# A change to a kernel

A Trainium2 kernel in raw Bass. Each change is traced through the code before it is run; then its result is given, and at the end why.

## The inputs

From the reference program:

~~~python
kernel_name = 'mk_gnn_preln_d2_gnn_r8_ef33e6'
~~~

The reference program's inputs, by name, type and shape:

~~~text
x: float32 [6250, 128]
src: int32 [206250]
dst: int32 [206250]
edge_weight: float32 [206250]
L0_gnn_W1: float32 [128, 128]
L0_gnn_b1: float32 [128]
L0_gnn_W2: float32 [128, 1]
L0_gnn_b2: float32 [1]
L0_gnn_W4: float32 [128, 128]
L0_gnn_b4: float32 [128]
L1_gnn_W1: float32 [128, 128]
L1_gnn_b1: float32 [128]
L1_gnn_gamma1: float32 [128]
L1_gnn_beta1: float32 [128]
L1_gnn_W2: float32 [128, 128]
L1_gnn_b2: float32 [128]
L1_gnn_gamma2: float32 [128]
L1_gnn_beta2: float32 [128]
~~~

## The kernel

This version passes the check below. Parts that the changes do not touch are left out, as marked.

~~~python
from contextlib import ExitStack
from functools import partial
import concourse.bass as bass
from concourse import mybir
F32, BF16, I32 = mybir.dt.float32, mybir.dt.bfloat16, mybir.dt.int32
ALU = mybir.AluOpType
ACT = mybir.ActivationFunctionType
AX = mybir.AxisListType
N = 6250
F = 128
E = 206250
P = 128
EPS = 1e-5
K = 8
GE = K * P
NG = -(-E // GE)
# ... lines 17 to 19 left out
NGP = NG + 2
EP = NGP * GE
GPP = 2
GROWS = NGP // GPP
U = 2
KU = K // U
TB = 4
NB = -(-(N + P) // (TB * P))
NT = NB * TB
NP = NT * P
# ... lines 30 to 38 stand in the diff
def ds(start, size):
    return bass.ds(start, size)
def build_program(nc, x, src, dst, ew, c, out):
    table0 = nc.dram_tensor("table0", (NP, 2 * F), F32).ap()
    pwin_d = nc.dram_tensor("pwin_d", (NP, 3 * F), BF16).ap()
    table1 = nc.dram_tensor("table1", (NODE_TILES * P, F), F32).ap()
    table2 = nc.dram_tensor("table2", (NODE_TILES * P, F), F32).ap()
    sums0 = nc.dram_tensor("sums0", (NP, AW), F32).ap()
    sums1 = nc.dram_tensor("sums1", (NP, F), F32).ap()
    sums2 = nc.dram_tensor("sums2", (NP, F), F32).ap()
# ... lines 49 to 54 stand in the diff
            return ctx.enter_context(nc.sbuf_tensor(name, shape, dt))
        def pb(name, shape, dt=F32):
            return ctx.enter_context(nc.psum_tensor(name, shape, dt))
        def sem(name):
            return ctx.enter_context(nc.semaphore(name))
        X = sb("X", [P, NT, F])
        A = sb("A", [P, NT, AW])
        H = sb("H", [P, NT, F])
        Q = sb("Q", [P, NT, F])
        G = sb("G", [P, NT, F])
        mv = sb("mv", [P, NT, 2])
        rstd = sb("rstd", [P, NT])
# ... lines 67 to 86 stand in the diff
        b2col = sb("b2col", [P, 1])
# ... lines 88 to 99 stand in the diff
        var = sb("var", [P, TB, 2])
        sdev = sb("sdev", [P, TB, 2])
        inv = sb("inv", [P, TB, 2])
# ... lines 103 to 110 stand in the diff
        eww = [sb(f"eww{b}", [P, K]) for b in range(2)]
        pwin = [sb(f"pwin{b}", [P, 3 * F], BF16) for b in range(2)]
        rows = [sb(f"rows{u}", [P, KU, 2 * F]) for u in range(2 * U)]
        ohT = [sb(f"ohT{b}", [P, K, P], BF16) for b in range(2)]
        oh = [sb(f"oh{b}", [P, K, P]) for b in range(2)]
        eqm = sb("eqm", [P, K, P])
        shift = [sb(f"shift{b}", [P, P]) for b in range(2)]
        diff = sb("diff", [P, KU, F])
        gated = sb("gated", [P, KU, F])
# ... lines 120 to 131 stand in the diff
        g_ew = eww[0][:, 0:1]
        g_dstf = eww[0][:, 1:2]
        g_cnt = eww[0][:, 2:3]
        g_dup = eww[0][:, 3:4]
        g_z = eww[0][:, 4:5]
        g_row = eqm[:, 0, :].bitcast(I32)
        g_eq = oh[0][:, 0, :]
        g_low = oh[0][:, 1, :]
        g_from = rows[0][:, 0, :]
        g_to = rows[1][:, 0, :]
# ... lines 142 to 165 stand in the diff
        zeroed = sem("zeroed")
        tables_ready = [sem(f"tables_ready{n}") for n in range(3)]
        pass_done = [sem(f"pass_done{n}") for n in range(3)]
        out_stored = sem("out_stored")
        def node_sems(tag, names):
# ... lines 171 to 182 stand in the diff
            s = {name: [sem(f"{name}{n}_{b}") for b in range(2)] for name in pairs.split()}
            s["rows_ready"] = [sem(f"rows_ready{n}_{u}") for u in range(2 * U)]
            s["rows_used"] = [sem(f"rows_used{n}_{u}") for u in range(2 * U)]
            if n == 0:
                s["gated"], s["sig"] = sem("gated0"), sem("sig0")
                s["g_z"], s["g_w"] = s["gated"], s["sig"]
# ... lines 189 to 195 left out
        sums = [sums0, sums1, sums2]
        widths = [AW, F, F]
        def blk(t, i):
            return t[:, ds(i * TB, TB), :]
        def per_node(t, i):
            return t[:, ds(i * TB, TB)].unsqueeze(2).broadcast_to([P, TB, F])
        def per_feature(v):
            return v[:, :].unsqueeze(1).broadcast_to([P, TB, F])
        def rows_of(t, i):
            return t[ds(i * (TB * P), TB * P), :].rearrange("(t p) f -> p t f", p=P)
        def by_group(t):
            return t.rearrange("r (g e) -> r g e", g=GPP)
        def tile_of(t, i, q):
            return t[:, ds(i * TB + q, 1), 0:F].rearrange("p a f -> p (a f)")
        def all_rows(t):
            return t.rearrange("(t p) f -> p t f", p=P)
        def wait_apart(e, *waits):
            for semaphore, value in waits:
                e.wait_ge(semaphore, value)
            e.sem_inc(passed, 1)
        def is_windowed(e):
            e.wait_ge(flag_ready, 1)
# ... lines 218 to 220 left out
        def in_quads(e, pair, tile_steps):
# ... lines 222 to 227 left out
            with e.Fori(0, LAG) as q:
                quad(q, {})
            with e.Fori(LAG, QUADS) as q:
                quad(q, tile_steps)
            with e.Fori(NIT - 1, NIT) as i:
                pair(i, True, lambda u: None)
        def first_node(e, g):
            return e.value_load(first_i[:, ds(g, 1)], min_val=0, max_val=N)
        block = ctx.enter_context(nc.Block())
# ... lines 237 to 269 stand in the diff
                sp.dma_start(idx[b][:, :], src[ds(g * GE, GE)].rearrange("(p j) -> p j", j=K)).then_inc(s["idx_ready"][b], 16)
            def load_rel(n, s, g, b):
                part = lambda a: a[ds(g * GE, GE)]
                if n == 0:
                    sp.dma_start(relr[b][:, :], part(relr_d).partition_broadcast(P)).then_inc(s["rel_ready"][b], 16)
                sp.dma_start(relp[b][:, :], part(relp_d).rearrange("(p j) -> p j", j=K)).then_inc(s["rel_ready"][b], 16)
                sp.dma_start(eww[b][:, :], part(ew).rearrange("(p j) -> p j", j=K)).then_inc(s["rel_ready"][b], 16)
            def load_pwin(s, first, b):
                sp.dma_start(pwin[b][:, :], pwin_d[ds(first, P), :]).then_inc(s["pwin_ready"][b], 16)
# ... lines 279 to 315 left out
            with sp.If(windowed):
                for n in range(3):
# ... lines 318 to 349 left out
                    rows_out(n, EARLY - 1, 1, EARLY - 1)
                    for b in range(2):
                        sp.wait_ge(s["stored"][b], 16 * (NIT + 1))
                    sums_in(n, EARLY, LATE, EARLY)
# ... lines 354 to 359 stand in the diff
                        sp.wait_ge(s["g_free"], k + 1)
                        part = lambda a: a[ds(k * P, P)].rearrange("(p a) -> p a", a=1)
                        sp.dma_start(g_src, part(src)).then_inc(s["g_nodes"], 16)
                        sp.dma_start(g_dst, part(dst)).then_inc(s["g_nodes"], 16)
                        sp.dma_start(g_ew, part(ew)).then_inc(s["g_edges"], 16)
                        sp.dma_start(g_row, dst[ds(k * P, P)].partition_broadcast(P)).then_inc(s["g_edges"], 16)
                    sp.wait_ge(pass_done[n], 1)
                    with sp.Fori(0, NB - 1) as k:
                        sums_in(n, k * TB, TB, k)
                        rows_out(n, k * TB, TB, k)
                    sums_in(n, (NB - 1) * TB, TB, NB - 1)
                    last_rows_out(n, (NB - 1) * TB, NB - 1)
                    if n < 2:
                        sp.wait_ge(nodes[n + 1]["row_stored"], 16 * NB)
                        sp.sem_inc(tables_ready[n + 1], 1)
                sp.wait_ge(out_stored, 16 * NB)
        @block.gpsimd
        def _(pool):
            small_ok = dict(allow_small_or_imprecise_dtypes=True)
            pool.iota(iota_row[:, :], pattern=[[1, P]], base=0, channel_multiplier=0, **small_ok).then_inc(iotas, 1)
# ... lines 380 to 398 stand in the diff
                width = 2 * F if n == 0 else F
                pool.wait_ge(tables_ready[n], 1)
                with pool.If(windowed):
                    with pool.Fori(0, NIT) as i:
# ... lines 403 to 411 left out
                with pool.Else():
                    with pool.Fori(0, NCH) as k:
# ... lines 414 to 421 left out
                        pool.indirect_dma_start(
                            out=g_acc[:, 0:widths[n]], out_offset=None, in_=sums[n],
                            in_offset=bass.IndirectOffsetOnAxis(ap=g_dst, axis=0)).then_inc(s["g_sums"], 16)
                        wait_apart(pool, (s["g_new"], k + 1))
                        pool.indirect_dma_start(
                            out=sums[n], out_offset=bass.IndirectOffsetOnAxis(ap=g_put, axis=0),
                            in_=g_new[:, 0:widths[n]], in_offset=None,
                            bounds_check=NP - 1, oob_is_err=False).then_inc(s["g_put"], 16)
                        wait_apart(pool, (s["g_put"], (k + 1) * 16))
                        pool.sem_inc(s["g_free"], 1)
                    pool.sem_inc(pass_done[n], 1)
# ... lines 433 to 440 stand in the diff
            act.dma_start(b2col[:, :], c["L0_gnn_b2"].partition_broadcast(P)).then_inc(ld_const, 16)
# ... lines 442 to 463 stand in the diff
                c = 2 if n == 0 else 1
                act.activation(sdev[:, 0:m, 0:c], var[:, 0:m, 0:c], ACT.Sqrt).then_inc(s["sd_ready"], 1)
            def relu(n, t, m, k):
                s = nodes[n + 1]
                act.wait_ge(s["normed"], k + 2)
                if n == 0:
                    for q in range(m):
                        done = act.activation(stage[:, q, :], tile_at(X, t, q), ACT.Relu, bias=nmrb[:, q:q + 1],
                                              scale=inv[:, q, 0:1])
                else:
                    done = act.activation(stage[:, 0:m, :], gated[:, 0:m, :], ACT.Relu)
                done.then_inc(s["stage_ready"], 1)
            def turned_rows(n, t, m, k):
                s = nodes[n + 1]
                act.wait_ge(s["tr_done"], k + 1)
                act.activation(hT[:, 0:m, :], psT[:, 0:m, :], ACT.Copy).then_inc(s["hT_ready"], 1)
            def act_pass(n, tile_steps):
                s = passes[n]
                w = widths[n]
                for b in range(2):
                    act.sem_inc(s["stored"][b], 16)
                if n == 0:
                    for u in range(2 * U):
                        act.sem_inc(s["rows_used"][u], 1)
                    act.sem_inc(s["sig"], 2)
                def gate_rows(i, b, h):
# ... lines 490 to 497 left out
                    for j in range(KU):
                        jj = h * KU + j
                        done = act.activation(V[b][:, jj, 0:F], rows[u][:, j, F:2 * F], ACT.Copy,
                                              scale=V[b][:, jj, C_W:C_W + 1])
                    done.then_inc(s["rows_used"][u], 1)
                def store_window(i, b):
# ... lines 504 to 510 left out
                    act.dma_start(sums[n][ds(first, P), :], R[b][:, 0:w]).then_inc(s["stored"][b], 16)
# ... lines 512 to 531 left out
                    act.preload_act_table(ACT.Sigmoid)
                    gate_rows(0, 0, 0)
                    gate_rows(0, 0, 1)
# ... lines 535 to 541 stand in the diff
                    for at, step in steps.items():
                        step(n, EARLY, LATE, EARLY)
                for b in range(2):
                    act.wait_ge(passes[2]["stored"][b], 16 * (NIT + 1))
            with act.Else():
                for n in range(3):
                    s = passes[n]
                    if n == 0:
                        with act.Fori(0, NCH) as k:
                            act.wait_ge(s["g_z"], k + 1)
                            act.activation(g_v[:, C_W:C_W + 1], g_z, ACT.Sigmoid, bias=b2col[:, 0:1]).then_inc(s["g_w"], 1)
                    with act.Fori(0, NB) as k:
                        deviation(n, k * TB, TB, k)
                        if n < 2:
                            relu(n, k * TB, TB, k)
# ... lines 557 to 583 stand in the diff
                for q in range(m):
                    done = pe.transpose(psT[:, q, :], stage[:, q, :], ident[:, :])
                done.then_inc(s["tr_done"], 1)
            def product(n, t, m, k):
                s = nodes[n + 1]
                pe.wait_ge(s["hT_ready"], k + 1)
                pe.wait_ge(s["out_done"], k + 1)
                for q in range(m):
                    done = pe.matmul(psO[:, q, 0:F], hT[:, q, :], WG[n][:, :], start=True, stop=True)
                done.then_inc(s["mm_done"], 1)
            def pe_pass(n, tile_steps):
                s = passes[n]
                w = widths[n]
                for b in range(2):
                    pe.sem_inc(s["acc_done"][b], 1)
                if n:
                    for u in range(2 * U):
                        pe.sem_inc(s["rows_used"][u], 1)
                def at_dst(i, b, h, back):
# ... lines 603 to 606 left out
                    for j in range(KU):
                        for part in range(3):
                            done = pe.matmul(psE[h][:, j, :], ohT[b][:, h * KU + j, :],
# ... lines 610 to 612 left out
                def sum_unit(i, b, h):
# ... lines 614 to 618 left out
                    for j in range(KU):
                        jj = h * KU + j
                        value = V[b][:, jj, 0:w] if n == 0 else rows[u][:, j, 0:F]
                        done = pe.matmul(psA[b][:, 0:w], oh[b][:, jj, :], value, start=(jj == 0), stop=False)
# ... lines 623 to 650 left out
            with pe.Else():
                for n in range(3):
                    s = passes[n]
                    w = widths[n]
                    with pe.Fori(0, NCH) as k:
                        pe.wait_ge(s["g_v"], k + 1)
                        pe.matmul(psA[0][:, 0:w], g_eq, g_v[:, 0:w], start=True, stop=True).then_inc(s["g_mm"], 1)
                    if n < 2:
                        with pe.Fori(0, NB) as k:
                            turn(n, k * TB, TB, k)
# ... lines 661 to 748 stand in the diff
                these = ds(t, m)
# ... lines 750 to 755 stand in the diff
                                                 ALU.mult, ALU.subtract)
# ... lines 757 to 763 stand in the diff
                    dve.tensor_tensor(A[:, these, 0:F], A[:, these, 0:F], G[:, these, :], ALU.add).then_inc(s["own"], 1)
                    dve.wait_ge(*own(1))
                    for q in range(m):
                        done = dve.scalar_tensor_tensor(tile_at(H, t, q), tile_at(A, t, q), dinv[:, ds(t + q, 1)],
# ... lines 768 to 782 stand in the diff
            def node_norm(n, t, m, k):
                s = nodes[n + 1]
                own = lambda step: (s["own"], k * OWN_STEPS[n] + step)
# ... lines 786 to 792 stand in the diff
                                             ALU.mult, ALU.mult).then_inc(s["normed"], 1)
                    return
                for q in range(m):
                    done = dve.scalar_tensor_tensor(diff[:, q, :], tile_at(H, t, q), mvb[:, q, 0:1], vec[f"gm{n}"][:, :],
                                                    ALU.subtract, ALU.mult)
                done.then_inc(s["own"], 1)
                dve.wait_ge(*own(6))
                for q in range(m):
                    done = dve.scalar_tensor_tensor(gated[:, q, :], diff[:, q, :], inv[:, q, 0:1], vec[f"bt{n}"][:, :],
                                                    ALU.mult, ALU.add)
                if n == 1:
                    done.then_inc(s["normed"], 1)
                else:
                    done.then_inc(s["own"], 1)
                    dve.wait_ge(*own(7))
                    dve.tensor_tensor(H[:, ds(t, m), :], gated[:, 0:m, :], X[:, ds(t, m), :], ALU.add).then_inc(s["normed"], 1)
            def node_scale(n, t, m, k):
                s = nodes[n + 1]
                dve.wait_ge(s["mm_done"], k + 1)
                dve.tensor_tensor(G[:, ds(t, m), :], psO[:, 0:m, 0:F],
                                  dinv[:, ds(t, m)].unsqueeze(2).broadcast_to([P, m, F]), ALU.mult).then_inc(s["out_done"], 1)
            for n in range(3):
                dve.sem_inc(nodes[n + 1]["normed"], 1)
                if n < 2:
                    dve.sem_inc(nodes[n + 1]["out_done"], 1)
# ... lines 818 to 878 left out
            with dve.If(windowed):
                for n in range(3):
                    steps = ({0: node_sums, 3: node_norm, 7: node_scale}, {0: node_sums, 3: node_norm, 6: node_scale},
                             {0: node_sums, 3: node_norm})[n]
                    dve_pass(n, {at: partial(step, n) for at, step in steps.items()})
# ... lines 884 to 889 stand in the diff
                    OWN = 8 if n == 0 else 4
                    gathers = 2 if n == 0 else 1
                    dve.sem_inc(s["g_free"], 1)
                    with dve.Fori(0, NCH) as k:
                        own = lambda m: dve.wait_ge(s["g_own"], k * OWN + m)
# ... lines 895 to 897 left out
                        own(1)
                        dve.tensor_scalar(g_eq, g_row, g_dstf, None, ALU.is_equal).then_inc(s["g_own"], 1)
                        own(2)
                        dve.tensor_tensor(g_low, g_eq, below[:, :], ALU.mult).then_inc(s["g_own"], 1)
                        own(3)
                        dve.tensor_reduce(g_cnt, g_low, AX.X, ALU.max).then_inc(s["g_own"], 1)
# ... lines 904 to 906 left out
                        if n == 0:
                            dve.tensor_tensor(diff[:, 0, :], g_to[:, 0:F], g_from[:, 0:F], ALU.subtract).then_inc(s["g_own"], 1)
                            own(5)
                            dve.tensor_tensor(diff[:, 1, :], diff[:, 0, :], vec["b1"][:, :], ALU.add).then_inc(s["g_own"], 1)
# ... lines 911 to 957 left out
~~~

## The check

Each version is built for the chip and then run in the instruction-level simulator with its race detector on. The run must end, and the outputs must be finite and agree with the reference within bounds. A version can fail by a data race, a semaphore race, a deadlock, NaN or inf, wrong values, a read of memory that it has not written, or a refusal by the build. The simulator fills memory that was never written with NaN and refuses most reads of bytes that still belong to an earlier tile. The race detector takes semaphore waits and drains, with what follows from them, as order. Queue order serves between TensorE's matmuls and transposes, except in the row-tile case below; on another engine it does not order a compute instruction's write after an earlier compute instruction's read, whatever the distance. It also counts as data races, when nothing orders them, two engines on one PSUM bank and 32-partition quadrant, reads included; two matmuls from different row tiles of one tiling mode into one bank and quadrant; and two Pool instructions in which different Q7 cores both read or both write the same 16 partitions, the cores being counted from each operand's start partition. A wait on an engine's compute instruction covers its earlier compute instructions. Most reads of SBUF or PSUM bytes last written under another tensor's name are refused, padding included.

## Change 1, to the kernel above

~~~diff
--- before.py
+++ after.py
@@ -30,9 +30,10 @@
 NODE_TILES = -(-N // P)
 QUADS = NG // 4
 LAG = 4
+HEAD = 4
 EARLY = QUADS - LAG
 LATE = NODE_TILES - EARLY
-OWN_STEPS = (5, 6, 7)
+OWN_STEPS = (6, 6, 7)
 C_W, C_ONE, C_EW = F, F + 1, F + 2
 AW = F + 3
 NCH = NG * K
@@ -49,6 +50,7 @@
     relp_d = nc.dram_tensor("relp_d", (EP,), F32).ap()
     relr_d = nc.dram_tensor("relr_d", (EP,), BF16).ap()
     base_d = nc.dram_tensor("base_d", (NGP,), F32).ap()
+    fits_d = nc.dram_tensor("fits_d", (GROWS,), F32).ap()
     ctx = ExitStack()
     with ctx:
         def sb(name, shape, dt=F32):
@@ -67,20 +69,19 @@
         nmr = sb("nmr", [P, NT])
         dinv = sb("dinv", [P, NT])
         g_i32 = G[:, :, :].rearrange("p t f -> p (t f)").bitcast(I32)
-        h_f32 = H[:, :, :].rearrange("p t f -> p (t f)")
         SP_E = GPP * GE
         dst_i = g_i32[0:GROWS, 0:SP_E]
         nxt_i = g_i32[0:GROWS, SP_E:2 * SP_E]
         gap = G[:, :, :].rearrange("p t f -> p (t f)")[0:GROWS, 2 * SP_E:3 * SP_E]
-        relp_all = h_f32[0:GROWS, 0:SP_E]
-        relr_all = h_f32[0:GROWS, SP_E:SP_E + SP_E // 2].bitcast(BF16)
-        zeros = h_f32[:, 4096:4096 + (NT // 4) * AW]
+        a_f32 = A[:, :, :].rearrange("p t f -> p (t f)")
+        relp_all = a_f32[0:GROWS, 0:SP_E]
+        relr_all = a_f32[0:GROWS, SP_E:SP_E + SP_E // 2].bitcast(BF16)
+        stats_x = a_f32[:, SP_E + SP_E // 2:SP_E + SP_E // 2 + NT * 6].rearrange("p (t c) -> p t c", c=6)
         ident = sb("ident", [P, P])
         iota_row = sb("iota_row", [P, P])
         iota_col = sb("iota_col", [P, 1])
         iota_dif = sb("iota_dif", [P, P])
         below = sb("below", [P, P])
-        ones_row = sb("ones_row", [1, P])
         W14 = sb("W14", [P, 2 * F])
         WG = [sb("WG1", [P, F]), sb("WG2", [P, F])]
         vec = {n: sb("v_" + n, [P, F]) for n in ("b1", "w2", "b4", "c1", "gm1", "bt1", "c2", "gm2", "bt2")}
@@ -88,12 +89,10 @@
         basef = sb("basef", [GROWS, GPP])
         span = sb("span", [GROWS, GPP])
         small = sb("small", [GROWS, 4])
-        bad = sb("bad", [P, 1])
-        badmax = sb("badmax", [1, 1])
+        fits = sb("fits", [GROWS, 1])
         flag = sb("flag", [1, 1], I32)
         first_i = sb("first_i", [1, NGP], I32)
-        leadmin = sb("leadmin", [1, 1])
-        in_time = sb("in_time", [1, 1])
+        worst = sb("worst", [1, 1])
         delta = sb("delta", [P, NGP])
         stats = sb("stats", [P, TB, 6])
         mvb = sb("mvb", [P, TB, 2])
@@ -103,8 +102,7 @@
         nmrb = sb("nmrb", [P, TB])
         stage = sb("stage", [P, TB, F])
         hT = sb("hT", [P, TB, P])
-        tst = sb("tst", [P, TB, 2 * F])
-        pw3 = sb("pw3", [P, TB, 3 * F], BF16)
+        tst = [sb(f"tst{b}", [P, TB, F]) for b in range(2)]
         idx = [sb(f"idx{b}", [P, K], I32) for b in range(2)]
         relp = [sb(f"relp{b}", [P, K]) for b in range(2)]
         relr = [sb(f"relr{b}", [P, GE], BF16) for b in range(2)]
@@ -120,12 +118,15 @@
         z = [sb(f"z{h}", [P, KU]) for h in range(U)]
         V = [sb(f"V{b}", [P, K, AW]) for b in range(2)]
         R = [sb(f"R{b}", [P, AW]) for b in range(2)]
-        pres = diff
-        one_row = eqm[0:1, :, :].rearrange("p a b -> p (a b)")
-        base_row = one_row[:, 0:NGP]
-        delta_row = one_row[:, NGP:2 * NGP]
-        need = one_row[:, 2 * NGP:2 * NGP + EARLY]
-        lead = one_row[:, 2 * NGP + EARLY:2 * NGP + 2 * EARLY]
+        pres = [diff, gated]
+        pw3 = [oh[b][:, :, :].rearrange("p a b -> p (a b)").bitcast(BF16)[:, 0:TB * 3 * F]
+               .rearrange("p (t c) -> p t c", t=TB) for b in range(2)]
+        stage_a = [stage, eqm[:, 0:TB, :]]
+        hT_a = [hT, eqm[:, TB:2 * TB, :]]
+        eq_f32 = a_f32[:, SP_E + SP_E // 2 + NT * 6:]
+        base_all = eq_f32[:, 0:NGP]
+        need = eq_f32[0:1, NGP:NGP + EARLY]
+        slack = eq_f32[0:1, NGP + EARLY:NGP + EARLY + GROWS + EARLY + (NG - 1) + 2]
         g_dst = idx[1][:, 0:1]
         g_src = idx[0][:, 0:1]
         g_put = idx[1][:, 1:2]
@@ -142,24 +143,28 @@
         g_acc = R[0]
         g_new = R[1]
         g_v = V[0][:, 0, :]
+        zeros = oh[1][:, :, :].rearrange("p a b -> p (a b)")[:, 0:TB * AW]
         psE = [pb(f"psE{h}", [P, KU, P]) for h in range(U)]
         psA = [pb(f"psA{b}", [P, 512]) for b in range(2)]
         psT = pb("psT", [P, TB, P])
         psO = pb("psO", [P, TB, 2 * F])
+        psT_a = [psT, psE[0]]
+        psP_a = [psO[:, 0:TB // 2, :].rearrange("p a (b f) -> p (a b) f", f=F),
+                 psA[0][:, :].rearrange("p (t f) -> p t f", f=F)]
+        psQ_a = [psO[:, TB // 2:TB, :].rearrange("p a (b f) -> p (a b) f", f=F),
+                 psA[1][:, :].rearrange("p (t f) -> p t f", f=F)]
         ld_edge = sem("ld_edge")
-        ld_x = sem("ld_x")
+        ld_x = [sem("ld_x0"), sem("ld_x1")]
         ld_const = sem("ld_const")
         ld_h = sem("ld_h")
         iotas = sem("iotas")
         passed = sem("passed")
         ident_ready = sem("ident_ready")
         pro = sem("pro")
-        bad_T = sem("bad_T")
         flag_ready = sem("flag_ready")
         base_ready = sem("base_ready")
+        base_stored = sem("base_stored")
         base_back = sem("base_back")
-        delta_mm = sem("delta_mm")
-        delta_ready = sem("delta_ready")
         rel_made = sem("rel_made")
         rel_stored = sem("rel_stored")
         zeros_ready = sem("zeros_ready")
@@ -171,12 +176,15 @@
             return {n: sem(f"{n}_{tag}") for n in names.split()}
         turned = "stage_ready tr_done hT_ready mm_done out_done row_stored "
         nodes = [
-            node_sems("a", "own own2 p_made h_copied pw_made win_stored " + turned),
+            node_sems("a", "own stage_ready tr_done hT_ready p_mm q_mm pw1_made p_made pres_made q_out pool_own pw_made"),
             node_sems("b", "sums_back own var_ready sd_ready normed " + turned),
             node_sems("c", "sums_back own var_ready sd_ready normed " + turned),
             node_sems("d", "sums_back own var_ready sd_ready normed"),
         ]
         stat, sd, norm, rs = sem("stat"), sem("sd"), sem("norm"), sem("rs")
+        h_stored = [sem("h_stored0"), sem("h_stored1")]
+        p_stored = [sem("p_stored0"), sem("p_stored1")]
+        win_stored = [sem("win_stored0"), sem("win_stored1")]
         def pass_sems(n):
             pairs = "idx_ready rel_ready oh_ready acc_done R_ready stored "
             pairs += "pwin_ready ohT_ready psE_ready psE_free z_ready" if n == 0 else "eq"
@@ -237,33 +245,46 @@
         @block.sync
         def _(sp):
             two = lambda a: a.rearrange("(g e) -> g e", e=GPP * GE)
+            head = HEAD * TB
+            sp.dma_start(X[:, 0:head, :], all_rows(x)[:, 0:head, :]).then_inc(ld_x[0], 16)
+            sp.dma_start(X[:, head:NT, :], all_rows(x)[:, head:NT, :]).then_inc(ld_x[1], 16)
             sp.dma_start(dst_i, two(dst[0:EP])).then_inc(ld_edge, 16)
             sp.dma_start(nxt_i, two(dst[1:EP + 1])).then_inc(ld_edge, 16)
-            sp.dma_start(X[:, :, :], all_rows(x)).then_inc(ld_x, 16)
-            sp.wait_ge(zeros_ready, 1)
-            for n in range(3):
-                quarter = NP // 4
-                for q in range(4):
-                    part = sums[n][q * quarter:(q + 1) * quarter, :].rearrange("(p r) c -> p (r c)", p=P)
-                    sp.dma_start(part, zeros[:, 0:NT // 4 * widths[n]]).then_inc(zeroed, 16)
+            s = nodes[0]
+            def store_h(i, b):
+                wait_apart(sp, (s["stage_ready"], i + 1))
+                sp.dma_start(rows_of(table0, i)[:, :, F:2 * F], stage_a[b][:, :, :]).then_inc(h_stored[b], 16)
+            def store_pair(j, blocks=2, ahead=2):
+                for b in range(blocks):
+                    i = 2 * j + b
+                    wait_apart(sp, (s["p_made"], i + 1))
+                    sp.dma_start(rows_of(table0, i)[:, :, 0:F], tst[b][:, :, :]).then_inc(p_stored[b], 16)
+                    wait_apart(sp, (s["pw_made"], i + 3))
+                    sp.dma_start(rows_of(pwin_d, i), pw3[b]).then_inc(win_stored[b], 16)
+                    if b < ahead:
+                        store_h(i + 2, b)
+            store_h(0, 0)
+            store_h(1, 1)
+            store_pair(0)
             sp.wait_ge(base_ready, 1)
-            sp.dma_start(base_d.rearrange("(g e) -> g e", e=GPP), basef[:, :]).then_inc(base_back, 16)
-            sp.wait_ge(base_back, 16)
-            sp.dma_start(base_row[:, :], base_d.rearrange("(a g) -> a g", a=1)).then_inc(base_back, 16)
-            sp.wait_ge(rel_made, GPP)
+            sp.dma_start(base_d.rearrange("(g e) -> g e", e=GPP), basef[:, :]).then_inc(base_stored, 16)
+            sp.dma_start(fits_d.rearrange("(g e) -> g e", e=1), fits[:, :]).then_inc(base_stored, 16)
+            sp.wait_ge(base_stored, 32)
+            sp.dma_start(base_all, base_d.partition_broadcast(P)).then_inc(base_back, 16)
+            sp.dma_start(slack[:, 0:GROWS], fits_d.rearrange("(a g) -> a g", a=1)).then_inc(base_back, 16)
+            store_pair(1)
+            sp.wait_ge(rel_made, 1)
             sp.dma_start(two(relp_d), relp_all).then_inc(rel_stored, 16)
             sp.dma_start(two(relr_d), relr_all).then_inc(rel_stored, 16)
-            s = nodes[0]
-            with sp.Fori(0, NB) as i:
-                wait_apart(sp, (s["p_made"], i + 1))
-                wait_apart(sp, (s["h_copied"], i + 2))
-                sp.dma_start(rows_of(table0, i), tst[:, :, :]).then_inc(s["row_stored"], 16)
-                sp.wait_ge(s["pw_made"], i + 1)
-                sp.dma_start(rows_of(pwin_d, i), pw3[:, :, :]).then_inc(s["win_stored"], 16)
-            sp.wait_ge(s["row_stored"], 16 * (NB + 1))
-            sp.wait_ge(s["win_stored"], 16 * (NB + 1))
+            with sp.Fori(2, NB // 2 - 1) as j:
+                store_pair(j)
+            store_pair(NB // 2 - 1, ahead=1)
+            store_pair(NB // 2, blocks=1, ahead=0)
+            for b in range(2):
+                sp.wait_ge(h_stored[b], 16 * ((NB + 1 - b) // 2 + 1))
+                sp.wait_ge(p_stored[b], 16 * ((NB + 1 - b) // 2 + 1))
+                sp.wait_ge(win_stored[b], 16 * ((NB + 1 - b) // 2 + 1))
             sp.wait_ge(rel_stored, 32)
-            sp.wait_ge(zeroed, 16 * 12)
             sp.sem_inc(tables_ready[0], 1)
             sp.dma_start(H[:, :, :], all_rows(table0)[:, :, F:2 * F]).then_inc(ld_h, 16)
             def load_idx(s, g, b):
@@ -354,6 +375,12 @@
                     last_rows_out(n, EARLY, EARLY)
                 sp.wait_ge(out_stored, 16 * (EARLY + 2))
             with sp.Else():
+                sp.wait_ge(zeros_ready, 1)
+                for n in range(3):
+                    with sp.Fori(0, NB) as i:
+                        part = sums[n][ds(i * (TB * P), TB * P), :].rearrange("(p r) c -> p (r c)", p=P)
+                        sp.dma_start(part, zeros[:, 0:TB * widths[n]]).then_inc(zeroed, 16)
+                sp.wait_ge(zeroed, 16 * 3 * NB)
                 for n in range(3):
                     s = passes[n]
                     with sp.Fori(0, NCH) as k:
@@ -380,19 +407,19 @@
             pool.iota(iota_col[:, :], pattern=[[0, 1]], base=0, channel_multiplier=1, **small_ok).then_inc(iotas, 1)
             pool.iota(need[:, :], pattern=[[P, EARLY]], base=P, channel_multiplier=0, **small_ok).then_inc(iotas, 1)
             pool.iota(iota_dif[:, :], pattern=[[-1, P]], base=0, channel_multiplier=1, **small_ok).then_inc(iotas, 1)
-            pool.wait_ge(ld_edge, 32)
-            pool.wait_ge(pro, 1)
-            for q in range(GPP):
-                pool.tensor_scalar(by_group(relp_all)[:, q, :], by_group(dst_i)[:, q, :], basef[:, q:q + 1], None,
-                                   ALU.subtract)
-                pool.tensor_scalar(by_group(relr_all)[:, q, :].rearrange("r (j p) -> r p j", j=K),
-                                   by_group(dst_i)[:, q, :].rearrange("r (p j) -> r p j", j=K),
-                                   basef[:, q:q + 1], None, ALU.subtract).then_inc(rel_made, 1)
             s = nodes[0]
-            pool.sem_inc(s["h_copied"], 1)
-            with pool.Fori(0, NB) as i:
-                wait_apart(pool, (s["stage_ready"], i + 1), (s["row_stored"], 16 * i + 16))
-                pool.tensor_copy(tst[:, :, F:2 * F], stage[:, :, :]).then_inc(s["h_copied"], 1)
+            pool.sem_inc(s["pw_made"], 2)
+            def split_pair(j, blocks=2):
+                for b in range(blocks):
+                    i = 2 * j + b
+                    wait_apart(pool, (s["pres_made"], i + 3), (win_stored[b], 16 * j + 16))
+                    pool.tensor_copy(pw3[b][:, :, F:2 * F], pres[b][:, :, :]).then_inc(s["pool_own"], 1)
+                    wait_apart(pool, (s["pool_own"], i + 1))
+                    pool.tensor_tensor(pw3[b][:, :, 2 * F:3 * F], pres[b][:, :, :], pw3[b][:, :, F:2 * F], ALU.subtract)\
+                        .then_inc(s["pw_made"], 1)
+            with pool.Fori(0, NB // 2) as j:
+                split_pair(j)
+            split_pair(NB // 2, 1)
             windowed = is_windowed(pool)
             for n in range(3):
                 s = passes[n]
@@ -433,8 +460,8 @@
         @block.scalar
         def _(act):
             act.dma_start(ident[:, :], c["identity"]).then_inc(ident_ready, 16)
-            act.dma_start(W14[:, 0:F], c["L0_gnn_W1"]).then_inc(ld_const, 16)
-            act.dma_start(W14[:, F:2 * F], c["L0_gnn_W4"]).then_inc(ld_const, 16)
+            act.dma_start(W14[:, 0:F], c["L0_gnn_W1"]).then_inc(ident_ready, 16)
+            act.dma_start(W14[:, F:2 * F], c["L0_gnn_W4"]).then_inc(ident_ready, 16)
             act.dma_start(WG[0][:, :], c["L1_gnn_W1"]).then_inc(ld_const, 16)
             act.dma_start(WG[1][:, :], c["L1_gnn_W2"]).then_inc(ld_const, 16)
             act.dma_start(vec["w2"][:, :], c["L0_gnn_W2"].rearrange("f a -> (f a)").partition_broadcast(P)).then_inc(ld_const, 16)
@@ -442,22 +469,53 @@
             for v, name in (("b1", "L0_gnn_b1"), ("b4", "L0_gnn_b4"), ("c1", "L1_gnn_b1"), ("gm1", "L1_gnn_gamma1"),
                             ("bt1", "L1_gnn_beta1"), ("c2", "L1_gnn_b2"), ("gm2", "L1_gnn_gamma2"), ("bt2", "L1_gnn_beta2")):
                 act.dma_start(vec[v][:, :], c[name].partition_broadcast(P)).then_inc(ld_const, 16)
-            act.wait_ge(ld_const, 16 * 14)
             s = nodes[0]
-            act.wait_ge(stat, 1)
-            act.activation(rstd[:, :], rstd[:, :], ACT.Sqrt).then_inc(sd, 1)
-            act.wait_ge(rs, 1)
-            act.sem_inc(s["hT_ready"], 1)
-            with act.Fori(0, NB) as i:
+            NH = NB // 2
+            def deviations(part, lo, hi):
+                act.wait_ge(stat, part + 1)
+                act.activation(rstd[:, lo:hi], rstd[:, lo:hi], ACT.Sqrt).then_inc(sd, 1)
+                act.wait_ge(rs, part + 1)
+            def relu_a(j, i, b):
                 act.wait_ge(s["tr_done"], i + 1)
-                act.wait_ge(s["h_copied"], i + 1)
+                act.wait_ge(h_stored[b], 16 * j + 16)
                 for t in range(TB):
                     at = ds(i * TB + t, 1)
-                    done = act.activation(stage[:, t, :], tile_of(X, i, t), ACT.Relu, bias=nmr[:, at], scale=rstd[:, at])
+                    done = act.activation(stage_a[b][:, t, :], tile_of(X, i, t), ACT.Relu, bias=nmr[:, at], scale=rstd[:, at])
                 done.then_inc(s["stage_ready"], 1)
-                act.wait_ge(s["tr_done"], i + 2)
-                act.wait_ge(s["mm_done"], i + 1)
-                act.activation(hT[:, :, :], psT[:, :, :], ACT.Copy).then_inc(s["hT_ready"], 1)
+            def turned_a(i, b):
+                act.wait_ge(s["tr_done"], i + 3)
+                act.wait_ge(s["q_mm"], i + 1)
+                act.activation(hT_a[b][:, :, :], psT_a[b][:, :, :], ACT.Copy).then_inc(s["hT_ready"], 1)
+            def products_a(j, i, b):
+                act.wait_ge(s["p_mm"], i + 1)
+                act.wait_ge(win_stored[b], 16 * j + 16)
+                act.activation(pw3[b][:, :, 0:F], psP_a[b], ACT.Copy).then_inc(s["pw1_made"], 1)
+                act.wait_ge(s["q_mm"], i + 3)
+                act.activation(blk(Q, i), psQ_a[b], ACT.Copy).then_inc(s["q_out"], 1)
+            def pair_a(j, blocks=2, relus=2, turns=2):
+                for b in range(blocks):
+                    i = 2 * j + b
+                    if b < relus:
+                        relu_a(j + 1, i + 2, b)
+                    if b < turns:
+                        turned_a(i + 1, 1 - b)
+                    products_a(j, i, b)
+            act.sem_inc(s["q_mm"], 2)
+            act.sem_inc(s["tr_done"], 2)
+            for b in range(2):
+                act.sem_inc(h_stored[b], 16)
+                act.sem_inc(win_stored[b], 16)
+            deviations(0, 0, HEAD * TB)
+            relu_a(0, 0, 0)
+            relu_a(0, 1, 1)
+            turned_a(0, 0)
+            pair_a(0)
+            deviations(1, HEAD * TB, NT)
+            with act.Fori(1, NH - 1) as j:
+                pair_a(j)
+            pair_a(NH - 1, relus=1)
+            pair_a(NH, blocks=1, relus=0, turns=0)
+            act.wait_ge(ld_const, 16 * 12)
             def deviation(n, t, m, k):
                 s = nodes[n + 1]
                 act.wait_ge(s["var_ready"], k + 1)
@@ -535,7 +593,6 @@
                 in_quads(act, pair, tile_steps)
             windowed = is_windowed(act)
             with act.If(windowed):
-                act.wait_ge(tables_ready[0], 1)
                 for n in range(3):
                     steps = ({0: deviation, 2: relu, 4: turned_rows}, {0: deviation, 1: relu, 2: turned_rows}, {0: deviation})[n]
                     act_pass(n, {at: partial(step, n) for at, step in steps.items()})
@@ -557,27 +614,35 @@
                             turned_rows(n, k * TB, TB, k)
         @block.tensor
         def _(pe):
-            pe.wait_ge(ident_ready, 16)
-            pe.wait_ge(pro, 8)
-            pe.transpose(psT[0:1, 0, :], bad[:, :], ident[:, :]).then_inc(bad_T, 1)
-            pe.wait_ge(delta_ready, 1)
-            pe.matmul(psA[0][:, 0:NGP], ones_row[:, :], delta_row[:, :], start=True, stop=True).then_inc(delta_mm, 1)
-            pe.wait_ge(ld_const, 16 * 14)
-            pe.wait_ge(pro, 9)
+            pe.wait_ge(ident_ready, 48)
             s = nodes[0]
-            pe.sem_inc(s["tr_done"], 1)
-            pe.sem_inc(s["mm_done"], 1)
-            with pe.Fori(0, NB) as i:
+            def turn_a(i, b):
                 pe.wait_ge(s["stage_ready"], i + 1)
                 pe.wait_ge(s["hT_ready"], i + 1)
                 for t in range(TB):
-                    done = pe.transpose(psT[:, t, :], stage[:, t, :], ident[:, :])
+                    done = pe.transpose(psT_a[b][:, t, :], stage_a[b][:, t, :], ident[:, :])
                 done.then_inc(s["tr_done"], 1)
-                pe.wait_ge(s["hT_ready"], i + 2)
-                pe.wait_ge(s["out_done"], i + 1)
+            def products_a(i, b):
+                pe.wait_ge(s["hT_ready"], i + 3)
+                pe.wait_ge(s["pres_made"], i + 1)
                 for t in range(TB):
-                    done = pe.matmul(psO[:, t, :], hT[:, t, :], W14[:, :], start=True, stop=True)
-                done.then_inc(s["mm_done"], 1)
+                    done = pe.matmul(psP_a[b][:, t, :], hT_a[b][:, t, :], W14[:, 0:F], start=True, stop=True)
+                done.then_inc(s["p_mm"], 1)
+                pe.wait_ge(s["q_out"], i + 1)
+                for t in range(TB):
+                    done = pe.matmul(psQ_a[b][:, t, :], hT_a[b][:, t, :], W14[:, F:2 * F], start=True, stop=True)
+                done.then_inc(s["q_mm"], 1)
+            for name in ("hT_ready", "pres_made", "q_out"):
+                pe.sem_inc(s[name], 2)
+            turn_a(0, 0)
+            with pe.Fori(0, NB // 2) as j:
+                for b in range(2):
+                    turn_a(2 * j + b + 1, 1 - b)
+                    products_a(2 * j + b, b)
+            products_a(NB - 1, 0)
+            pe.wait_ge(ld_const, 16 * 12)
+            pe.wait_ge(s["pres_made"], NB + 2)
+            pe.wait_ge(s["q_out"], NB + 2)
             def turn(n, t, m, k):
                 s = nodes[n + 1]
                 pe.wait_ge(s["stage_ready"], k + 1)
@@ -661,88 +726,85 @@
                             product(n, k * TB, TB, k)
         @block.vector
         def _(dve):
-            dve.memset(zeros, 0.0).then_inc(zeros_ready, 1)
-            dve.memset(ones_row[:, :], 1.0)
-            dve.memset(bad[:, :], -1.0)
             for b in range(2):
                 dve.memset(V[b][:, :, C_ONE:C_ONE + 1], 1.0)
             dve.wait_ge(iotas, 4)
             dve.tensor_scalar(below[:, :], iota_dif[:, :], 0.0, None, ALU.is_gt)
+            s = nodes[0]
+            def statistics(part, lo, hi):
+                dve.wait_ge(ld_x[part], 16)
+                with dve.Fori(lo, hi) as i:
+                    for q in range(TB):
+                        done = dve.bn_stats(stats_x[:, ds(i * TB + q, 1), :].rearrange("p a c -> p (a c)"), tile_of(X, i, q))
+                    done.then_inc(s["own"], 1)
+                dve.wait_ge(s["own"], hi + part)
+                for t in range(lo * TB, hi * TB):
+                    done = dve.bn_aggr(mv[:, t, :], stats_x[:, t, :])
+                done.then_inc(s["own"], 1)
+                dve.wait_ge(s["own"], hi + part + 1)
+                at = slice(lo * TB, hi * TB)
+                dve.tensor_scalar(rstd[:, at].unsqueeze(2), mv[:, at, 1:2], EPS, None, ALU.add).then_inc(stat, 1)
+                dve.wait_ge(sd, part + 1)
+                dve.reciprocal(rstd[:, at], rstd[:, at]).then_inc(norm, 1)
+                dve.wait_ge(norm, part + 1)
+                dve.scalar_tensor_tensor(nmr[:, at].unsqueeze(2), mv[:, at, 0:1], -1.0, rstd[:, at].unsqueeze(2),
+                                         ALU.mult, ALU.mult).then_inc(rs, 1)
+            def rows_pair(j, blocks=2):
+                for b in range(blocks):
+                    i = 2 * j + b
+                    dve.wait_ge(s["p_mm"], i + 1)
+                    dve.wait_ge(p_stored[b], 16 * j + 16)
+                    dve.tensor_tensor(tst[b][:, :, :], psP_a[b], per_feature(vec["b1"]), ALU.subtract).then_inc(s["p_made"], 1)
+                    dve.wait_ge(s["pw1_made"], i + 1)
+                    dve.wait_ge(s["pw_made"], i + 1)
+                    dve.tensor_tensor(pres[b][:, :, :], psP_a[b], pw3[b][:, :, 0:F], ALU.subtract).then_inc(s["pres_made"], 1)
+            for b in range(2):
+                dve.sem_inc(p_stored[b], 16)
+            statistics(0, 0, HEAD)
+            statistics(1, HEAD, NB)
+            dve.wait_ge(ld_const, 16 * 12)
+            rows_pair(0)
             dve.wait_ge(ld_edge, 32)
             dve.tensor_copy(basef[:, :].unsqueeze(2), by_group(dst_i)[:, :, 0:1]).then_inc(pro, 1)
             dve.tensor_tensor(gap, nxt_i, dst_i, ALU.subtract).then_inc(pro, 1)
             dve.wait_ge(pro, 1)
-            dve.sem_inc(base_ready, 1)
             dve.tensor_tensor(span[:, :].unsqueeze(2), by_group(dst_i)[:, :, GE - 1:GE], basef[:, :].unsqueeze(2),
                               ALU.subtract).then_inc(pro, 1)
             dve.wait_ge(pro, 3)
             dve.tensor_reduce(small[:, 0:1], gap, AX.X, ALU.min).then_inc(pro, 1)
             dve.tensor_reduce(small[:, 1:2], span[:, :], AX.X, ALU.max).then_inc(pro, 1)
             dve.wait_ge(pro, 5)
-            dve.tensor_scalar(small[:, 2:3], small[:, 1:2], float(1 - P), None, ALU.add).then_inc(pro, 1)
-            dve.tensor_scalar(small[:, 3:4], small[:, 0:1], -1.0, None, ALU.mult).then_inc(pro, 1)
+            dve.tensor_scalar(small[:, 2:3], small[:, 1:2], -1.0, float(P - 1), ALU.mult, ALU.add).then_inc(pro, 1)
+            dve.wait_ge(pro, 6)
+            dve.tensor_tensor(fits[:, :], small[:, 2:3], small[:, 0:1], ALU.min).then_inc(base_ready, 1)
+            rows_pair(1)
+            for q in range(GPP):
+                dve.tensor_scalar(by_group(relp_all)[:, q, :], by_group(dst_i)[:, q, :], basef[:, q:q + 1], None,
+                                  ALU.subtract)
+                done = dve.tensor_scalar(by_group(relr_all)[:, q, :].rearrange("r (j p) -> r p j", j=K),
+                                         by_group(dst_i)[:, q, :].rearrange("r (p j) -> r p j", j=K),
+                                         basef[:, q:q + 1], None, ALU.subtract)
+            done.then_inc(rel_made, 1)
+            with dve.Fori(2, NB // 2) as j:
+                rows_pair(j)
+            dve.memset(delta[:, 0:1], 0.0)
+            dve.wait_ge(base_back, 32)
+            dve.tensor_tensor(delta[:, 1:NGP], base_all[:, 1:NGP], base_all[:, 0:NGP - 1], ALU.subtract).then_inc(pro, 1)
+            dve.tensor_copy(first_i[:, :], base_all[0:1, :])
+            at = GROWS
+            dve.tensor_tensor(slack[:, at:at + EARLY], base_all[0:1, 4 * (LAG - 1):4 * (QUADS - 1):4], need[:, :], ALU.subtract)
+            at += EARLY
             dve.wait_ge(pro, 7)
-            dve.tensor_tensor(bad[0:GROWS, :], small[:, 2:3], small[:, 3:4], ALU.max).then_inc(pro, 1)
-            dve.wait_ge(bad_T, 1)
-            dve.tensor_reduce(badmax[:, :], psT[0:1, 0, :], AX.X, ALU.max).then_inc(pro, 1)
-            dve.memset(delta_row[:, 0:1], 0.0)
-            dve.wait_ge(base_back, 32)
-            dve.tensor_copy(first_i[:, :], base_row[:, :])
-            dve.tensor_tensor(delta_row[:, 1:NGP], base_row[:, 1:NGP], base_row[:, 0:NGP - 1], ALU.subtract)\
-               .then_inc(delta_ready, 1)
-            dve.wait_ge(delta_mm, 1)
-            dve.tensor_copy(delta[:, :], psA[0][:, 0:NGP]).then_inc(pro, 1)
-            dve.wait_ge(pro, 10)
-            dve.tensor_tensor(lead[:, :], base_row[:, 4 * (LAG - 1):4 * (QUADS - 1):4], need[:, :], ALU.subtract).then_inc(pro, 1)
-            dve.wait_ge(pro, 11)
-            dve.tensor_reduce(leadmin[:, :], lead[:, :], AX.X, ALU.min).then_inc(pro, 1)
-            dve.wait_ge(pro, 12)
-            dve.tensor_scalar(in_time[:, :], leadmin[:, :], 0.0, None, ALU.is_ge).then_inc(pro, 1)
-            dve.wait_ge(pro, 13)
-            dve.scalar_tensor_tensor(flag[:, :], badmax[:, :], 0.0, in_time[:, :], ALU.is_le, ALU.mult).then_inc(flag_ready, 1)
-            dve.wait_ge(ld_const, 16 * 14)
-            def block_stats(s, i, t):
-                for q in range(TB):
-                    done = dve.bn_stats(stats[:, q, :], tile_of(t, i, q))
-                done.then_inc(s["own2"], 1)
-                wait_apart(dve, (s["own2"], 3 * i + 1))
-                for q in range(TB):
-                    done = dve.bn_aggr(mvb[:, q, :], stats[:, q, :])
-                done.then_inc(s["own2"], 1)
-                dve.wait_ge(s["own2"], 3 * i + 2)
-                dve.tensor_copy(blk(mv, i), mvb[:, :, :]).then_inc(s["own2"], 1)
-            def finish_stats(s):
-                phase = nodes.index(s) + 1
-                dve.wait_ge(s["own2"], 3 * NB)
-                dve.tensor_scalar(rstd[:, :].unsqueeze(2), mv[:, :, 1:2], EPS, None, ALU.add).then_inc(stat, 1)
-                dve.wait_ge(sd, phase)
-                dve.reciprocal(rstd[:, :], rstd[:, :]).then_inc(norm, 1)
-                dve.wait_ge(norm, phase)
-                dve.scalar_tensor_tensor(nmr[:, :].unsqueeze(2), mv[:, :, 0:1], -1.0, rstd[:, :].unsqueeze(2),
-                                         ALU.mult, ALU.mult).then_inc(rs, 1)
-                dve.wait_ge(rs, phase)
-            s = nodes[0]
-            dve.wait_ge(ld_x, 16)
-            with dve.Fori(0, NB) as i:
-                block_stats(s, i, X)
-            finish_stats(s)
-            dve.sem_inc(s["out_done"], 1)
-            dve.sem_inc(s["row_stored"], 16)
-            dve.sem_inc(s["win_stored"], 16)
-            with dve.Fori(0, NB) as i:
-                dve.wait_ge(s["mm_done"], i + 2)
-                dve.wait_ge(s["row_stored"], 16 * i + 16)
-                dve.tensor_tensor(tst[:, :, 0:F], psO[:, :, 0:F], per_feature(vec["b1"]), ALU.subtract).then_inc(s["p_made"], 1)
-                dve.wait_ge(s["win_stored"], 16 * i + 16)
-                dve.tensor_copy(pw3[:, :, 0:F], psO[:, :, 0:F]).then_inc(s["own"], 1)
-                dve.wait_ge(s["own"], 3 * i + 1)
-                dve.tensor_tensor(pres[:, :, :], psO[:, :, 0:F], pw3[:, :, 0:F], ALU.subtract).then_inc(s["own"], 1)
-                dve.tensor_tensor(blk(Q, i), psO[:, :, F:2 * F], per_feature(vec["b4"]), ALU.add).then_inc(s["out_done"], 1)
-                dve.wait_ge(s["own"], 3 * i + 2)
-                dve.tensor_copy(pw3[:, :, F:2 * F], pres[:, :, :]).then_inc(s["own"], 1)
-                dve.wait_ge(s["own"], 3 * i + 3)
-                dve.tensor_tensor(pw3[:, :, 2 * F:3 * F], pres[:, :, :], pw3[:, :, F:2 * F], ALU.subtract)\
-                   .then_inc(s["pw_made"], 1)
+            dve.tensor_scalar(slack[:, at:at + NG - 1], delta[0:1, 1:NG], -1.0, float(P), ALU.mult, ALU.add)
+            at += NG - 1
+            dve.tensor_scalar(slack[:, at:at + 1], base_all[0:1, 0:1], -1.0, None, ALU.mult)
+            dve.tensor_scalar(slack[:, at + 1:at + 2], base_all[0:1, NG - 1:NG], float((NODE_TILES - 1) * P), None,
+                              ALU.subtract).then_inc(pro, 1)
+            dve.wait_ge(pro, 8)
+            dve.tensor_reduce(worst[:, :], slack, AX.X, ALU.min).then_inc(pro, 1)
+            dve.wait_ge(pro, 9)
+            dve.tensor_scalar(flag[:, :], worst[:, :], 0.0, None, ALU.is_ge).then_inc(flag_ready, 1)
+            rows_pair(NB // 2, 1)
             def node_sums(n, t, m, k):
                 s = nodes[n + 1]
                 own = lambda step: (s["own"], k * OWN_STEPS[n] + step)
@@ -750,6 +812,10 @@
                 dve.wait_ge(s["sums_back"], 16 * k + 16)
                 dve.wait_ge(s["normed"], k + 1)
                 if n == 0:
+                    dve.wait_ge(ld_h, 16)
+                    dve.tensor_tensor(Q[:, these, :], Q[:, these, :], vec["b4"][:, :].unsqueeze(1).broadcast_to([P, m, F]),
+                                      ALU.add).then_inc(s["own"], 1)
+                    dve.wait_ge(*own(1))
                     for q in range(m):
                         sum_w, count = (A[:, ds(t + q, 1), c:c + 1].rearrange("p a f -> p (a f)") for c in (C_W, C_ONE))
                         dve.scalar_tensor_tensor(tile_at(H, t, q), tile_at(H, t, q), sum_w, tile_at(A, t, q),
@@ -757,7 +823,7 @@
                         done = dve.scalar_tensor_tensor(tile_at(Q, t, q), tile_at(Q, t, q), count, tile_at(X, t, q),
                                                         ALU.mult, ALU.add)
                     done.then_inc(s["own"], 1)
-                    dve.wait_ge(*own(1))
+                    dve.wait_ge(*own(2))
                     dve.tensor_tensor(X[:, these, :], H[:, these, :], Q[:, these, :], ALU.add).then_inc(s["own"], 1)
                     into = X
                 else:
@@ -768,15 +834,16 @@
                                                         vec[f"c{n}"][:, :], ALU.mult, ALU.add)
                     done.then_inc(s["own"], 1)
                     into = H
-                wait_apart(dve, own(2))
+                z = 1 if n == 0 else 0
+                wait_apart(dve, own(2 + z))
                 for q in range(m):
                     done = dve.bn_stats(stats[:, q, :], tile_at(into, t, q))
                 done.then_inc(s["own"], 1)
-                wait_apart(dve, own(3))
+                wait_apart(dve, own(3 + z))
                 for q in range(m):
                     done = dve.bn_aggr(mvb[:, q, :], stats[:, q, :])
                 done.then_inc(s["own"], 1)
-                dve.wait_ge(*own(4))
+                dve.wait_ge(*own(4 + z))
                 if n == 0:
                     dve.tensor_scalar(var[:, 0:m, 1:2], A[:, these, C_EW:C_EW + 1], 1.0, None, ALU.add)
                 dve.tensor_scalar(var[:, 0:m, 0:1], mvb[:, 0:m, 1:2], EPS, None, ALU.add).then_inc(s["var_ready"], 1)
@@ -786,7 +853,7 @@
                 c = 2 if n == 0 else 1
                 dve.wait_ge(s["sd_ready"], k + 1)
                 dve.reciprocal(inv[:, 0:m, 0:c], sdev[:, 0:m, 0:c]).then_inc(s["own"], 1)
-                dve.wait_ge(*own(5))
+                dve.wait_ge(*own(6 if n == 0 else 5))
                 if n == 0:
                     dve.tensor_copy(dinv[:, ds(t, m)].unsqueeze(2), inv[:, 0:m, 1:2])
                     dve.scalar_tensor_tensor(nmrb[:, 0:m].unsqueeze(2), mvb[:, 0:m, 0:1], -1.0, inv[:, 0:m, 0:1],
@@ -884,6 +951,8 @@
                     for at, step in steps.items():
                         step(n, EARLY, LATE, EARLY)
             with dve.Else():
+                dve.wait_ge(tables_ready[0], 1)
+                dve.memset(zeros, 0.0).then_inc(zeros_ready, 1)
                 for n in range(3):
                     s = passes[n]
                     w = widths[n]
~~~

### Trace

1. The hunks, in diff order.
   - Constants: `HEAD = 4`, `OWN_STEPS` becomes (6, 6, 7).
   - `fits_d` in DRAM is added. `relp_all`, `relr_all`, `stats_x`, `base_all`, `need` and `slack` become views of A. `ones_row`, `bad`, `badmax`, `leadmin` and `in_time` go; `fits` and `worst` arrive.
   - `tst` becomes two buffers, `pw3` views of `oh[b]`, `pres` is diff/gated, `stage_a`/`hT_a` use eqm, and `zeros` moves into `oh[1]`.
   - PSUM: `psT_a`, `psP_a`, `psQ_a` are views of psT, psE[0], psO, psA.
   - Semaphores: `ld_x` pair, `base_stored`, `h_stored`, `p_stored`, `win_stored`, and new names in `nodes[0]`.
   - SP: split X load, `store_h`, `store_pair`, base/fits round trip; zero stores move into the Else branch.
   - Pool: `split_pair` replaces the rel arithmetic and the h copy.
   - ACT: `deviations`, `relu_a`, `turned_a`, `products_a`, `pair_a`; the W14 loads now count on `ident_ready`.
   - PE: `turn_a`, `products_a` with separate P and Q products.
   - DVE: `statistics`, `rows_pair`, flag arithmetic, and the b4 add in `node_sums` with shifted own steps.

2. Sizes. NG = 202, NGP = 204, GROWS = 102, QUADS = 50, EARLY = 46, NODE_TILES = 49, NB = 13, NT = 52. A has 52*131 = 6812 floats per partition. `relp_all` takes 0:2048, `relr_all` 2048:3072, `stats_x` 3072:3384. `eq_f32` starts at 3384, and `slack` is 102+46+201+2 = 351 long and ends at 3384+601 = 3985. They fit and are disjoint. `pw3` needs 1536 bf16 of the 2048 in `oh[b]`, and `zeros` needs 524 floats of 1024. The slack columns written are 0:102 by DMA, then 46, 201, 1, 1, so all 351 are written before the reduce.

3. PSUM placement. psO is [P, 4, 256] fp32, 4 KiB, two banks. `psP_a[0]` is its first bank and `psQ_a[0]` its second; `psP_a[1]` is psA[0] and `psQ_a[1]` is psA[1]. P and Q therefore never share a bank, and each matmul writes 128 columns within one bank.

4. Can the PE/ACT loop stall? PE adds 2 to `hT_ready`, `pres_made`, `q_out`; ACT adds 2 to `q_mm`, `tr_done`. `turn_a(0)` needs `stage_ready` 1 and `hT_ready` 1. `turned_a(0)` needs `tr_done` 3 and `q_mm` 1. `turn_a(1)` needs `stage_ready` 2. `products_a(0)` needs `hT_ready` 3 and `pres_made` 1. ACT's `pair_a(0)` needs `h_stored[0]` 32, supplied by `store_h(0, 0)`, then `p_mm` 1 and `q_mm` 3. None of its waits needs the second DVE statistics, so `deviations(1, ...)` is reached and `stat` 2 arrives.

5. Middle trip, i = 4. `relu_a(2, 4, 0)` wants `h_stored[0]` 48, which is the init 16 plus stores 0 and 2; `store_pair(0)` supplies store 2. DVE at i = 2 wants `p_stored[0]` 32, also from `store_pair(0)`. SP's wait on `base_ready` sits before `store_pair(1)`, and DVE increments it before `rows_pair(1)`. `rel_made` comes after `rows_pair(1)` and SP waits for it after `store_pair(1)`. The order is consistent.

6. Last trip. The PE turns run 0..12 and the products 0..11 plus `products_a(NB - 1, 0)`. `pair_a(NH - 1, relus=1)` makes relu 12. `store_pair(5, ahead=1)` stores h 12. The final waits are 16*8 for b = 0 (seven stores plus init) and 16*7 for b = 1 (six plus init). They balance, and no deadlock is seen.

7. Semaphore origins. Could the first `win_stored[b]` wait, 16, be met by a DMA instead of ACT's `sem_inc`? The first DMA waits for `pw_made` 3, which needs Pool after its own wait of 16. Only ACT's increment meets it. `tr_done` is alike: PE increments after `stage_ready`, which follows ACT's seed.

8. Reuse of SBUF. `pres[b]` rewritten at i waits `pw_made >= i + 1`, seed 2, so Pool's split of i-2 is done. ACT's write of `pw3[b]` waits for `win_stored[b]`, whose DMA follows `pw_made`, which follows `pres_made`; the DVE read of `pw3` is covered. `stage_a[b]` is covered by `tr_done` and `h_stored`, `hT_a[b]` by `q_mm`.

9. Who reads `psP_a[b]`? ACT does in `products_a`:
   `act.wait_ge(s["p_mm"], i + 1)`, `act.wait_ge(win_stored[b], 16 * j + 16)`, then `act.activation(pw3[b][:, :, 0:F], psP_a[b], ACT.Copy)`.
   DVE does in `rows_pair`:
   `dve.wait_ge(s["p_mm"], i + 1)`, `dve.wait_ge(p_stored[b], 16 * j + 16)`, then `dve.tensor_tensor(tst[b][:, :, :], psP_a[b], ...)`.
   Is one ordered after the other? DVE waits `pw1_made` only after the `tst` instruction, so that orders just its second read, the `pres` subtraction. ACT has no wait on `p_made`.

10. Follow indirect paths for i = 0. ACT's `win_stored[0]` 16 is its own seed, and its other earlier waits are `stat` 1, `rs` 1, `tr_done`, `h_stored`, `q_mm`, `p_mm`, none after DVE's `tst` work. DVE's path before `tst` holds `sd` 2, and ACT posts that after `pair_a(0)`, which contains `products_a` for i = 0 and 1. DVE's `sd` wait in `statistics(1, ...)` therefore orders ACT's reads of blocks 0 and 1 before DVE's. The suspicion closes for the first pair.

11. Blocks 2 and up have no such later `sd` wait. At i = 2, j = 1, b = 0: ACT waits `p_mm` 3 and `win_stored[0]` 32. That store follows block 0's `pw_made`, so it says nothing of block 2's `tst`. DVE waits `p_mm` 3 and `p_stored[0]` 32, block 0's store, and its last wait on `pw1_made` was 2. At i = 4 the same holds, with 48 and 48. Both engines are released by the same matmul and read the same psO bank, in all four quadrants. For b = 1 the bank is psA[0]. The Trainium skill's PSUM page says ScalarE and VectorE reading one bank × quadrant together raise `PSUM_COLLISION`, read against read included, and the check counts this too.

12. PE against the readers: `pres_made >= i + 1` covers both P reads of i-2, because `pres` follows `pw1_made`. `q_out` covers Q. With the b4 add in `node_sums`, `node_sums` and `node_norm` together use own steps 1 to 6 for n = 0, matching OWN_STEPS[0] = 6. Parts of the passes are left out and cannot be judged here.

13. Weighing. Counts, trips and space close. The fault left is the unordered ACT Copy and DVE subtract on `psP_a[b]` from block 2 on, a bank conflict by reads with no semaphore path either way. Nothing found comes before it. The forecast is a data race.

Verdict before the run: it fails with a data race (chance of passing: 7 in 100).

### Result

The version failed with a data race.

~~~text
PsumBankConflict: PSUM bank conflict (core 0): Activation READ(psO) and the earlier DVE READ(psO) both use PSUM bank 5, partitions 0-31, and nothing orders them: the earlier instruction is DVE instruction #125 and engine Activation is only synchronized with DVE instructions through #115.
Prior Instruction I-4896 : DVE TensorTensor wait:S[p_stored0]>=32 out=[dt.float32@tst0_set:[[512, 128], [1, 512]]] in=[dt.float32@psO_set:[[1024, 128], [1, 512]], dt.float32@v_b1_set:[[128, 128], [0, 4], [1, 128]]] op=AluOpType.subtract  update:S[p_made_a]++1
Current Instruction I-2127 : ACT Activation wait:S[win_stored0]>=R[Activation_tmp_2124] out=[dt.bfloat16@oh0_set:[[2048, 128], [384, 4], [1, 128]]] in=[dt.float32@psO_set:[[1024, 128], [1, 512]], 0, 1, 0] func=ActivationFunctionType.Copy  update:S[pw1_made_a]++1
~~~

## Trying a fix

Step 11 found this fault. The DVE subtract into `tst0`, released by `p_stored0` at 32, is block 2's. The Activation Copy from psO to `oh0` is `products_a`. They meet in bank 5; Activation is synchronized with DVE only through #115, not #125. `rows_pair` needs `pw1_made` before its first read.

~~~diff
--- before.py
+++ after.py
@@ -755,6 +755,6 @@
                     dve.wait_ge(s["p_mm"], i + 1)
                     dve.wait_ge(p_stored[b], 16 * j + 16)
+                    dve.wait_ge(s["pw1_made"], i + 1)
                     dve.tensor_tensor(tst[b][:, :, :], psP_a[b], per_feature(vec["b1"]), ALU.subtract).then_inc(s["p_made"], 1)
-                    dve.wait_ge(s["pw1_made"], i + 1)
                     dve.wait_ge(s["pw_made"], i + 1)
                     dve.tensor_tensor(pres[b][:, :, :], psP_a[b], pw3[b][:, :, 0:F], ALU.subtract).then_inc(s["pres_made"], 1)
~~~

Both DVE reads of `psP_a[b]` now follow ACT's Copy of that block, for both banks. A wait on `p_made` in ACT would instead deadlock on pair 0, since DVE needs `sd` 2 first. No new cycle appears: the Copy of block i needs only the window store, h store and `pres` of earlier blocks, not `p_made` of block i. All counts stay. The remaining risk is a fault in the later passes that this one hid. Chance of passing: 83 in 100.

The patched version passed the check.

The pass confirms that `pw1_made` before `tst` orders both readers in every block; it says nothing of a chip, where the patched version was not run. The patch cures the fault; the subtract now waits for all that the Copy waits for as well. The forecast's "needs only the window store, h store and `pres` of earlier blocks" is false: for blocks 0 to 10 the preceding `relu_a(j + 1, i + 2, b)` waits for block i's own h store. That store needs no `p_made` of block i, so no deadlock follows.

## Why change 1 failed

The deciding rule stands in the check and in the Trainium skill's PSUM page: two engines on one bank and quadrant, reads included, need an order. A shared wait on the producing matmul gives none. Before the change DVE made all the reads of psO in this loop. A chip would be exposed as well: the page measured `PSUM_COLLISION`, status 1004 and mostly wrong data for overlapping ScalarE and VectorE reads. This kernel on a chip: not run.

The trace in hindsight. The forecast before the first run was right, by the right cause. Steps 9 and 11 decided it, and step 10 rightly set blocks 0 and 1 aside: the message names a block 2 wait.

Step 12 declined to judge the left-out parts of the passes. The patched version, which differs only by the moved wait, passed the check; a run takes only one branch of `windowed`, so the pass does not show the other to be right. The trace named no second fault, and the run showed none.

To carry over. When one of several accesses to a PSUM bank and quadrant, reads included, moves to another engine, look for an order between the accesses of the two engines, direct or through other engines, for every block. An order found for the first blocks may end with the prologue.
